# A change to a kernel

A Trainium2 kernel in raw Bass. Each change is traced through the code before it is run; then its result is given, and at the end why.

## The inputs

From the reference program:

~~~python
kernel_name = 'mk_macaron_d4_jaxref_r8_8adc66'
~~~

The reference program's inputs, by name, type and shape:

~~~text
L0_attn_x: float32 [4, 512, 128]
L0_attn_w_qkv: float32 [384, 128]
L0_attn_w_out: float32 [128, 128]
L0_attn_rel_emb: float32 [129, 8]
L0_ffn_input_patterns: float32 [1024, 128]
L0_ffn_process_input_weights: float32 [512, 1024]
L0_ffn_process_values: float32 [512, 64]
L0_ffn_output_input_weights: float32 [1024, 64]
L0_ffn_output_patterns: float32 [1024, 128]
L1_attn_Wq: float32 [128, 128]
L1_attn_Wk: float32 [128, 128]
L1_attn_Wv: float32 [128, 128]
L1_attn_Wo: float32 [128, 128]
L1_attn_Wb: float32 [128, 16]
L1_attn_bb: float32 [16]
L1_ffn_in_proj_w: float32 [384, 128]
L1_ffn_in_proj_b: float32 [384]
L1_ffn_out_proj_w: float32 [128, 128]
L1_ffn_out_proj_b: float32 [128]
L1_ffn_gate_w: float32 [8, 128]
L1_ffn_gate_b: float32 [8]
L1_ffn_expert_w: float32 [8, 128, 128]
L1_ffn_expert_b: float32 [8, 128]
L1_ffn_ln1_w: float32 [128]
L1_ffn_ln1_b: float32 [128]
L1_ffn_ln2_w: float32 [128]
L1_ffn_ln2_b: float32 [128]
L2_attn_Wqkv: float32 [384, 128]
L2_attn_Wout: float32 [128, 128]
L2_ffn_router_w: float32 [128, 8]
L2_ffn_router_b: float32 [8]
L2_ffn_w1: float32 [8, 128, 1024]
L2_ffn_b1: float32 [8, 1024]
L2_ffn_w2: float32 [8, 512, 128]
L2_ffn_b2: float32 [8, 128]
L3_attn_Wq: float32 [128, 128]
L3_attn_bq: float32 [128]
L3_attn_Wk: float32 [128, 128]
L3_attn_bk: float32 [128]
L3_attn_Wv: float32 [128, 128]
L3_attn_bv: float32 [128]
L3_attn_Wo: float32 [128, 128]
L3_attn_bo: float32 [128]
L3_ffn_wqkv: float32 [2, 128, 1536]
L3_ffn_q_scale: float32 [2, 64]
L3_ffn_k_scale: float32 [2, 64]
L3_ffn_wo: float32 [2, 512, 128]
L3_ffn_ln_g: float32 [2, 128]
L3_ffn_ln_b: float32 [2, 128]
L3_ffn_w1: float32 [2, 128, 682]
L3_ffn_b1: float32 [2, 682]
L3_ffn_w2: float32 [2, 341, 128]
L3_ffn_b2: float32 [2, 128]
~~~

## The kernel

This version passes the check below. Parts that the changes do not touch are left out, as marked.

~~~python
from contextlib import ExitStack, contextmanager
import numpy as np
import concourse.bass as bass
from concourse import mybir
F32 = mybir.dt.float32
BF16 = mybir.dt.bfloat16
I32 = mybir.dt.int32
ALU = mybir.AluOpType
ACT = mybir.ActivationFunctionType
AX = mybir.AxisListType
P = 128
B, L, D = 4, 512, 128
# ... lines 13 to 16 left out
NE = 8
# ... lines 18 to 48 left out
ROWS = [[("l1f_exp_b", NE * D)],
# ... lines 50 to 53 left out
    at, out = 0, {}
# ... lines 55 to 92 left out
class Lane:
    def __init__(self, m, notes, bank, w):
        self.at, self.w, self.n, self.parts = m.ps[:, bank, :], w, 0, []
        self.atb = m.psb[:, bank, :]
        self.spare, self.read = False, None
        self.note, self.filled, self.taken = notes, notes("filled"), notes("taken")
# ... lines 99 to 106 left out
    after, parts = stream
    total = sum(span for span, _ in parts)
    begun = 0.0
    waiting = True
    for span, engines in parts:
        if name in engines:
            for t in engines[name](eng):
                yield (begun + min(t, span)) / total
                if waiting:
                    after(eng)
                    waiting = False
        begun += span
def started(name, eng, streams):
    steps = [program(stream, name, eng) for stream in streams]
    for step in steps:
        next(step, None)
    return steps
def in_order(name, eng, streams, order, begun=None, following=None, gate=None):
    steps, ahead = begun or started(name, eng, streams), None
    for i, n in runs(order):
        if i < 0 and ahead is None:
            gate(eng)
            ahead = started(name, eng, following)
        for _ in range(n):
            next(steps[i] if i >= 0 else ahead[i + AHEAD], None)
    return ahead
AHEAD = ord("a") - ord("A")
def runs(order):
    at = 0
    while at < len(order):
        end = at + 1
        while end < len(order) and order[end].isdigit():
            end += 1
        yield ord(order[at]) - ord("a"), int(order[at + 1:end])
        at = end
def weave(name, eng, streams):
    live = []
    for i, stream in enumerate(streams):
        steps = program(stream, name, eng)
        t = next(steps, None)
        if t is not None:
            live.append([t, i, steps])
    while live:
        first = min(live, key=lambda s: (s[0], s[1]))
        t = next(first[2], None)
        if t is None:
            live.remove(first)
        else:
            first[0] = max(t, first[0])
def merge(name, eng, streams, orders, begun=None, following=None, gate=None):
    if name in orders:
        return in_order(name, eng, streams, orders[name], begun, following, gate)
    if begun is None:
        weave(name, eng, streams)
FILL = 256
FILL_AT = {"l0_ffn": 4, "l0_attn": 3, "l1_attn": 5, "l2_ffn": 5}
def fillers(nc, m, bank, n):
    out = m.ps[:, bank, L - FILL:L].rearrange("p (a b) -> p a b", b=P)
    def tensor(pe):
        for _ in range(n):
            yield 0.0
            nc.tensor.matmul(out, m.identb, m.identb.unsqueeze(1).to_broadcast([P, FILL // P, P]), start=True, stop=True)
    return [(1.0, dict(tensor=tensor))]
def slot(nc, notes, streams, orders):
    with nc.Block() as block:
        @block.tensor
        def _(pe):
            merge("tensor", pe, streams, orders)
        @block.vector
        def _(dve):
            merge("vector", dve, streams, orders)
        @block.scalar
        def _(act):
            merge("scalar", act, streams, orders)
        @block.gpsimd
        def _(pool):
            merge("gpsimd", pool, streams, orders)
        @block.sync
        def _(sp):
            merge("sync", sp, streams, orders)
# ... lines 187 to 195 stand in the diff
    return ap.rearrange("p t (h e) -> p t h e", e=HD)
def v_heads(v):
    return v[:, :, 0:9 * H].rearrange("p t (h e) -> p t h e", e=9)
def normalize(nc, m, lane, src, dst, ready=None, gain=None, shift=None, out_T=None, col_gain=None, col_shift=None):
    w = lane.w
    norm_step, pow_done, norm_ready = lane.note("norm_step"), lane.note("pow_done"), lane.note("norm_ready")
    f = lane.fills(1) if out_T is not None else None
    def vector(dve):
        yield 0.0
        n = Count()
        if ready is not None:
            dve.wait_ge(*ready)
        for t in range(NT):
            nc.vector.bn_stats(w.st6[:, t, :], src[:, t, :]).then_inc(norm_step, 1)
            n.up()
        yield 1.0
        dve.wait_ge(norm_step, n.n)
        for t in range(NT):
            nc.vector.bn_aggr(w.mv[:, t, :], w.st6[:, t, :]).then_inc(norm_step, 1)
            n.up()
        yield 1.5
        dve.wait_ge(norm_step, n.n)
        nc.vector.tensor_scalar(w.ve[:, 0:NT], w.mv[:, :, 1], EPS, None, ALU.add).then_inc(norm_step, 1)
        n.up()
        yield 3.5
        dve.wait_ge(pow_done, 1)
        for t in range(NT):
            ins = nc.vector.tensor_scalar(dst[:, t, :], src[:, t, :], w.mv[:, t, 0:1], w.rstd[:, t:t + 1],
                                          ALU.subtract, ALU.mult)
            if gain is None:
                ins.then_inc(norm_ready, 1)
            else:
                ins.then_inc(norm_step, 1)
        if gain is not None:
            yield 4.5
            dve.wait_ge(norm_step, n.up(NT))
            nc.vector.tensor_tensor(dst, dst, gain.unsqueeze(1).to_broadcast([P, NT, D]), ALU.mult).then_inc(norm_step, 1)
            yield 5.5
            dve.wait_ge(norm_step, n.up())
            nc.vector.tensor_tensor(dst, dst, shift.unsqueeze(1).to_broadcast([P, NT, D]),
                                    ALU.add).then_inc(norm_ready, NT)
    def gpsimd(pool):
        yield 2.0
        pool.wait_ge(norm_step, 2 * NT + 1)
        nc.gpsimd.tensor_tensor(w.rstd[:, 0:NT], w.ve[:, 0:NT], m.weight["neg_half"], ALU.pow).then_inc(pow_done, 1)
    def tensor(pe):
        yield 4.5 if gain is None else 7.0
        if f > 0:
            pe.wait_ge(lane.taken, f)
        for t in range(NT):
            pe.wait_ge(norm_ready, NT if gain is not None else t + 1)
            ins = nc.tensor.transpose(lane.at[:, t * P:(t + 1) * P], dst[:, t, :], m.weight["ident"])
        ins.then_inc(lane.filled, 1)
    def scalar(act):
        yield 6.0 if gain is None else 8.5
        act.wait_ge(lane.filled, f + 1)
        if col_gain is None:
            nc.scalar.copy(out_T, lane.at).then_inc(lane.taken, 1)
        else:
            nc.scalar.activation(out_T, lane.at, ACT.Identity, bias=col_shift, scale=col_gain).then_inc(lane.taken, 1)
    span = (7.0 if gain is None else 10.0) if out_T is not None else (5.0 if gain is None else 7.0)
    if out_T is None:
        lane.add(span, vector=vector, gpsimd=gpsimd)
    else:
        lane.add(span, vector=vector, gpsimd=gpsimd, tensor=tensor, scalar=scalar)
    return norm_ready
def turn_tok(nc, m, lane, src, out_T, ready):
    f = lane.fills(1)
    def tensor(pe):
        yield 0.0
        pe.wait_ge(*ready)
        if f > 0:
            pe.wait_ge(lane.taken, f)
        for t in range(NT):
            ins = nc.tensor.transpose(lane.at[:, t * P:(t + 1) * P], src[:, t, :], m.weight["ident"])
        ins.then_inc(lane.filled, 1)
    def scalar(act):
        yield 1.5
        act.wait_ge(lane.filled, f + 1)
        nc.scalar.copy(out_T, lane.at).then_inc(lane.taken, 1)
# ... lines 276 to 338 left out
        for i, (s, at) in enumerate(((0, 3), (0, 5), (1, 2))):
# ... lines 340 to 582 left out
class Ranks:
# ... lines 584 to 598 left out
    def count(self, pe, c):
        nc, w = self.nc, self.w
        pe.wait_ge(self.compared, c + 1)
        for t in range(self.chunks):
            nc.tensor.matmul(self.out[:, t:t + 1], w.before[c % 2][:, t * P:(t + 1) * P], self.m.onesb[:, 0:1],
                             start=(c == 0 and t == 0), stop=True, skip_group_check=True)
        nc.tensor.matmul(self.out[:, c:c + 1], w.tied[:, c % 2, :], self.m.onesb[:, 0:1], start=False, stop=True,
# ... lines 606 to 618 left out
    at = [banks[(f + i) % N] for i in range(CI + 3)]
# ... lines 620 to 832 left out
        at, step = unit[0][0] * NT + unit[0][1], NT if len(unit) > 1 and unit[0][1] == unit[1][1] else 1
# ... lines 834 to 2344 left out
def macaron(nc, packs, experts, stream, rel_emb, rows, masks, rope3, qk_scale, x_in, out):
    ctx = ExitStack()
    with ctx:
        def sb(name, *shape, dt=F32):
            return ctx.enter_context(nc.sbuf_tensor(name, [P, *shape], dt))[(slice(None),) * (1 + len(shape))]
# ... lines 2350 to 2353 left out
        m.x, m.y = [sb(f"x{b}", NT, D) for b in range(B)], [sb(f"y{b}", NT, D) for b in range(B)]
        m.weight, m.row_at, m.rotary = {}, {}, {}
        m.stream, m.experts = stream, experts
        hands = []
        for p in range(2):
            a = Buffers()
            a.p = p
            whole = sb(f"hand{p}", 4096 + 2048 + NT * VW + 2048)
# ... lines 2362 to 2373 left out
            a.hT = whole[:, s + 1536:s + 2048]
            a.Vs = whole[:, s:s + NT * VW].rearrange("p (t n) -> p t n", t=NT)
            a.otok2 = sb(f"otok{p}", 4 * L)
            a.otok = a.otok2.rearrange("p (c n) -> p c n", c=4)
            a.sel = sb(f"sel{p}", NT, NE)
            a.wv, a.acc = sb(f"wv{p}", CI), sb(f"acc{p}", CI)
            hands.append(a)
        m.ring = [hands[1].whole[:, i * EXPERT:(i + 1) * EXPERT] for i in range(PLACES - 1)]
        for a in hands:
            a.xs = a.whole[:, (PLACES - 1) * EXPERT:(PLACES - 1) * EXPERT + TILES * P]
        q = m.places = Buffers()
        q.tiles, q.first, q.start = sb("tiles_of", NE), sb("first_of", NE), sb("start_of", NE)
        q.expert, q.at = sb("expert_at", TILES), sb("at", NT)
        m.expert_of = [sb(f"expert_of{b}", TILES, dt=mybir.dt.int32) for b in range(B)]
        m.row_of = [sb(f"row_of{b}", NT, dt=mybir.dt.uint32) for b in range(B)]
        m.core = sb("core", 5632)
        m.ring.append(m.core[:, 3584:3584 + EXPERT])
        m.l0f = Buffers()
        m.l0f.piw = m.core[:, 0:4096]
        m.l0f.oiw = hands[1].whole[:, 4096:5120]
        m.l0f.diag = m.core[:, 4608:4864].rearrange("p (s n) -> p s n", s=2)
        s = m.pre = Buffers()
        pre = sb("pre", 7680)
        s.stkk = pre[:, 0:2048].bitcast(BF16).rearrange("p (t h n) -> p t h n", t=NT, h=H)
        s.raw = pre[:, 2048:3072].rearrange("p (t n) -> p t n", t=NT)
        s.raw_heads = pre[:, 2048:3072].rearrange("p (t s h e) -> p t s h e", t=NT, s=2, e=HD)
        s.qk = pre[:, 3072:4096].rearrange("p (t n) -> p t n", t=NT)
        s.tmp = s.rel = pre[:, 4096:6144].rearrange("p (i n) -> p i n", i=4)
        s.res = pre[:, 4096:5120].rearrange("p (t s h e) -> p t s h e", t=NT, s=2, e=HD)
        s.h = pre[:, 6144:6656].rearrange("p (t n) -> p t n", t=NT)
        s.hT, s.hT2 = pre[:, 6656:7168], pre[:, 7168:7680]
        s.sorted = pre[:, 0:TILES * D].rearrange("p (t d) -> p t d", t=TILES)
        q.over = pre[:, 2048:2080].rearrange("p (e k) -> p e k", e=NE)
        q.earlier = pre[:, 2080:2144].rearrange("p (a b) -> p a b", a=NE)
        q.begun = pre[:, 2144:2144 + TILES * (NE - 1)].rearrange("p (t e) -> p t e", t=TILES)
        q.row = pre[:, 2240:2272].rearrange("p (t e) -> p t e", t=NT)
        s.raw3 = pre[:, 0:2048].rearrange("p (s n) -> p s n", s=2)
        s.sq, s.rot = pre[:, 2048:3072], pre[:, 3072:4096]
        s.qt = pre[:, 4096:6144].rearrange("p (s n) -> p s n", s=2)
        s = m.post = Buffers()
        post = sb("post", 4096)
        s.ot = s.h = post[:, 0:512].rearrange("p (t n) -> p t n", t=NT)
        s.hT, s.oT = post[:, 512:1024], post[:, 1024:1536]
        s.gel = post[:, 1024:2560].rearrange("p (c n) -> p c n", c=NC3)
        s.gated = post[:, 2560:4096].rearrange("p (c n) -> p c n", c=NC3)
        s.sel = sb("sel_post", NT, NE)
        m.l0f.op = post[:, 2688:3712]
        def ranker(at, row, before, tied, n):
            w = Buffers()
            w.row = row
            w.before = [t.bitcast(BF16) for t in before]
            w.tied = tied.bitcast(BF16).rearrange("p (s n) -> p s n", s=2)
            w.acc, w.wv, w.ex = sb(f"acc_{at}", n), sb(f"wv_{at}", n), sb(f"ex_{at}", n)
            return w
        m.rank_pre = ranker("pre", pre[:, 5120:6144], (pre[:, 7168:7680], pre[:, 6144:6656]), pre[:, 6656:6784], CI)
        m.rank_core = ranker("core", m.core[:, 4096:4608], (m.core[:, 4864:5120], m.core[:, 5120:5376]), m.core[:, 5376:5504], CP)
        m.rank_post = ranker("post", post[:, 512:1536], (post[:, 1536:2048], post[:, 2048:2560]), post[:, 2560:2688], CI)
        work = []
        for i in range(2):
            w = Buffers()
            w.st6, w.mv, w.ve, w.rstd = sb(f"st6_{i}", NT, 6), sb(f"mv_{i}", NT, 2), sb(f"ve_{i}", NT), sb(f"rstd_{i}", NT)
            w.gp, w.gl, w.g4, w.grank = (sb(f"gp_{i}", NT, NE), sb(f"gl_{i}", NT, NE), sb(f"g4_{i}", 3 * NT),
                                         sb(f"grank_{i}", NT, NE))
            w.cmp = (pre[:, 4096:4608], post[:, 1536:2048])[i].rearrange("p (i t a b) -> p i t a b", i=2, t=NT, a=NE)
            w.rsum = sb(f"divisor_{i}", NT * H)
            work.append(w)
        m.nm, m.sums, m.rsum = sb("nm", NT * H), sb("sums", NT * H), sb("rsum", NT * H)
        m.aggv = sb("aggv", 2)
        m.ss, m.beta = sb("ss", 2, NT * 2 * H), sb("beta", NT, H)
        m.rooting = pre[:, 5120:5120 + NT * 2 * H]
        m.identb, m.negcausal, m.negblock = sb("identb", P, dt=BF16), sb("negcausal", P, dt=BF16), sb("negblock", P, dt=BF16)
        m.negwin, m.negfirst = sb("negwin", P, dt=BF16), sb("negfirst", P, dt=BF16)
        m.rotary["cos"], m.rotary["sin"] = sb("cos3", DEPTH, NT, 2, LHD), sb("sin3", DEPTH, NT, 2, LHD)
        m.EX = sb("EX", REL, dt=BF16)
        m.far = sb("far", 64, dt=BF16)
        totals = [offsets(fields)[1] for fields in LEVELS]
        shared = sb("weights13", max(totals[1], totals[3]))
        wt = [sb("weights0", totals[0]), shared[:, 0:totals[1]], sb("weights2", totals[2]), shared[:, 0:totals[3]]]
        for fields, t in zip(LEVELS, wt):
            for name, (at, n) in offsets(fields)[0].items():
# ... lines 2454 to 2462 stand in the diff
        m.sorted_out = [nc.dram_tensor(f"sorted_out{p}", [TILES * P, D], F32).ap() for p in range(2)]
        sorted_set = ctx.enter_context(nc.semaphore("sorted_set"))
        m.scattered, m.back = ctx.enter_context(nc.semaphore("scattered")), ctx.enter_context(nc.semaphore("back"))
        m.scatters, m.backs = Count(), Count()
        m.shear_parts = (nrows - 2) // (2 * P) + 1
        m.shear_set = [ctx.enter_context(nc.semaphore(f"shear{p}_set")) for p in range(2)]
        l1_loaded, l2_loaded, m.l3_loaded = (ctx.enter_context(nc.semaphore(f"{n}_loaded")) for n in ("l1", "l2", "l3"))
        neg = post[:, 0:512]
        notes = Notes(nc)
        first_in, small_in = notes("first_in"), notes("small_in")
        row_in, rope_in, emb_in = (ctx.enter_context(nc.semaphore(n)) for n in ("row_in", "rope_in", "emb_in"))
        mk = m.core[:, 0:5 * P]
        rt = pre[:, 0:2 * NT * 2 * LHD].rearrange("p (a t s e) -> p a t s e", a=2, t=NT, s=2)
        qs = pre[:, 1024:1024 + DEPTH * 2 * LHD].rearrange("p (l s e) -> p l s e", l=DEPTH, s=2)
        emb = [pre[0:REL, 1280 + i * HD:1280 + (i + 1) * HD] for i in range(3)]
        est = pre[0:REL, 1312:1376].bitcast(BF16)
        rowf = [pre[:, 1536 + i * ROW_COLS:1536 + (i + 1) * ROW_COLS] for i in range(2)]
        rowp = [pre[:, 3584 + i * 512:3584 + (i + 1) * 512].bitcast(BF16) for i in range(3)]
        with nc.Block() as block:
            @block.sync
            def _(sp):
                sp.dma_start(m.x[0], x_in[0:1].rearrange("o (t p) d -> p (o t) d", p=P)).then_inc(first_in, 16)
                sp.dma_start(wt[0], packs[0]).then_inc(first_in, 16)
                sp.dma_start(wt[1][:, 0:L0_COLS], packs[1][:, 0:L0_COLS]).then_inc(first_in, 16)
                for b in range(1, B):
                    sp.dma_start(m.x[b], x_in[b:b + 1].rearrange("o (t p) d -> p (o t) d", p=P)).then_inc(first_in, 16)
                sp.wait_ge(first_in, 16 * (B + 2))
            @block.scalar
            def _(act):
                act.dma_start(mk, masks).then_inc(small_in, 16)
                act.dma_start(emb[0], rel_emb).then_inc(emb_in, 16)
                act.dma_start(rt.rearrange("p a t s e -> p (a t s e)"), rope3).then_inc(rope_in, 16)
                act.dma_start(qs.rearrange("p l s e -> p (l s e)"),
                              qk_scale.to_broadcast([P, DEPTH * 2 * LHD])).then_inc(rope_in, 16)
# ... lines 2497 to 2502 stand in the diff
            def _(dve):
# ... lines 2504 to 2509 stand in the diff
                for i, dst in enumerate((m.identb, m.negcausal, m.negblock, m.negwin, m.negfirst)):
                    nc.vector.tensor_copy(dst[:, :], mk[:, i * P:(i + 1) * P])
        nc.clear_and_free_semaphores(notes.made)
        nc.all_engine_barrier(sem_only=True)
        def fill_shear(p):
            def sync(sp):
                body = m.shear[p][0:(nrows - 2) * RW].rearrange("(a p w) -> p a w", p=P, w=2 * RW)
                for i in range(m.shear_parts - 1):
                    yield (i + 1) / m.shear_parts
                    sp.dma_start(body[:, i, :], neg).then_inc(m.shear_set[p], 16)
                sp.dma_start(m.shear[p][(nrows - 2) * RW:nrows * RW].rearrange("(p w) -> p w", p=1),
                             neg[0:1, :]).then_inc(m.shear_set[p], 16)
            return [(1.0, dict(sync=sync))]
        def split_rows(notes):
            row_step, row_moved = notes("row_step"), notes("row_moved")
            def vector(dve):
                yield 0.35
                dve.wait_ge(row_in, 16 * len(ROWS))
                nc.vector.tensor_copy(rowp[0], rowf[0]).then_inc(row_step, 1)
                yield 0.4
                dve.wait_ge(row_step, 1)
                nc.vector.tensor_tensor(rowf[1], rowf[0], rowp[0], ALU.subtract).then_inc(row_step, 1)
                yield 0.45
                dve.wait_ge(row_step, 2)
                nc.vector.tensor_copy(rowp[1], rowf[1]).then_inc(row_step, 1)
                yield 0.5
                dve.wait_ge(row_step, 3)
                nc.vector.tensor_tensor(rowf[0], rowf[1], rowp[1], ALU.subtract).then_inc(row_step, 1)
                yield 0.55
                dve.wait_ge(row_step, 4)
                nc.vector.tensor_copy(rowp[2], rowf[0]).then_inc(row_step, 1)
            def sync(sp):
                yield 0.0
                sp.dma_start(wt[1][:, L0_COLS:], packs[1][:, L0_COLS:]).then_inc(l1_loaded, 16)
                sp.dma_start(wt[2], packs[2]).then_inc(l2_loaded, 16)
                for i, fields in enumerate(ROWS):
                    n = offsets(fields)[1]
                    sp.dma_start(rowf[0][32 * i:32 * i + 1, 0:n], rows[i:i + 1, 0:n]).then_inc(row_in, 16)
                yield 0.6
                sp.wait_ge(row_step, 5)
                for i in range(len(ROWS)):
                    for k in range(3):
                        sp.dma_start(m.rowparts[32 * i + k:32 * i + k + 1, :],
                                     rowp[k][32 * i:32 * i + 1, :]).then_inc(row_moved, 16)
                yield 1.0
                sp.wait_ge(row_moved, 16 * 3 * len(ROWS))
            return [(1.0, dict(vector=vector, sync=sync))]
        def make_tables(notes):
            emb_step, emb_turned = notes("emb_step"), notes("emb_turned")
            def tensor(pe):
                yield 0.3
                pe.wait_ge(emb_step, 2 * 6 + 2)
                nc.tensor.transpose(m.psb[:, 4, 0:REL], est, m.identb[0:REL, 0:REL]).then_inc(emb_turned, 1)
            def vector(dve):
                n = Count()
                yield 0.05
                dve.wait_ge(emb_in, 16)
                for part, blocks in enumerate(((0, 2, 4), (1, 3), (5,))):
                    yield 0.05 + 0.05 * part
                    for base in (0, 64):
                        for i in blocks:
                            nc.vector.tensor_copy(est[:, base + HD * i:base + HD * (i + 1)], emb[part]).then_inc(emb_step, 1)
                            n.up()
                    dve.wait_ge(emb_step, n.n)
                    if part < 2:
                        nc.vector.tensor_tensor(emb[part + 1], emb[part], est[:, HD * blocks[0]:HD * (blocks[0] + 1)],
                                                ALU.subtract).then_inc(emb_step, 1)
                        dve.wait_ge(emb_step, n.up())
                yield 0.35
                dve.wait_ge(emb_turned, 1)
                nc.vector.tensor_copy(m.EX, m.psb[:, 4, 0:REL])
                dve.wait_ge(rope_in, 32)
                hl = LHD // 2
                for l in range(DEPTH):
                    yield 0.4 + 0.2 * l
                    nc.vector.tensor_tensor(m.rotary["cos"][:, l], rt[:, 0],
                                            qs[:, l].unsqueeze(1).to_broadcast([P, NT, 2, LHD]), ALU.mult)
                    for a, b in ((0, hl), (hl, 0)):
                        yield 0.5 + 0.2 * l
                        nc.vector.tensor_tensor(m.rotary["sin"][:, l, :, :, a:a + hl], rt[:, 1, :, :, a:a + hl],
# ... lines 2590 to 2601 left out
        def streams_of(k, notes, before, ends):
            streams = []
            if 0 <= k < len(units):
                sub, b = units[k]
                parts, ends.core, ends.left = SUBS[sub][2](nc, m, notes, hands[k % 2], b, SUBS[sub][4], before)
# ... lines 2607 to 2610 left out
            if k + 1 < len(units):
                sub, b = units[k + 1]
                lane = Lane(m, notes, 6, work[0])
# ... lines 2614 to 2618 left out
            if k >= 1:
                sub, b = units[k - 1]
                lane = Lane(m, notes, 7, work[1])
                ends.post = finished = SUBS[sub][3](nc, m, lane, hands[(k - 1) % 2], b, SUBS[sub][4])
                ends.read = reading(lane, finished)
                if sub == len(SUBS) - 1:
                    stored = notes("stored")
# ... lines 2626 to 2657 left out
            if k == 0:
                streams.append((nothing, split_rows(notes)))
            if k == 1:
                streams.append((nothing, make_tables(notes)))
# ... lines 2662 to 2684 left out
        for k in range(-1, first):
            notes = Notes(nc)
            slot(nc, notes, streams_of(k, notes, Ends(), Ends()), ORDERS[SLOT_ORDERS[k]] if k in SLOT_ORDERS else {})
# ... lines 2688 to 2690 left out
        slots, before = [], Ends()
# ... lines 2692 to 2758 left out
def lay_out(g, c):
# ... lines 2760 to 2806 left out
    rows = np.zeros((len(ROWS), ROW_COLS), np.float32)
    for i, fields in enumerate(ROWS):
# ... lines 2809 to 2831 left out
~~~

## The check

Each version is built for the chip and then run in the instruction-level simulator with its race detector on. The run must end, and the outputs must be finite and agree with the reference within bounds. A version can fail by a data race, a semaphore race, a deadlock, NaN or inf, wrong values, a read of memory that it has not written, or a refusal by the build. The simulator fills memory that was never written with NaN and refuses most reads of bytes that still belong to an earlier tile.

## Change 1, to the kernel above

~~~diff
--- before.py
+++ after.py
@@ -187,9 +187,9 @@
     nc.clear_and_free_semaphores(notes.made)
     nc.all_engine_barrier(sem_only=True)
 def add_row(nc, m, out, name, a=0, b=None, **kw):
-    p, at, n = m.row_at[name]
+    i, at, n = m.row_at[name]
     b = n if b is None else b
-    return nc.tensor.matmul(out, m.onesb[p:p + 3, :], m.rowparts[p:p + 3, at + a:at + b], start=False, stop=True, **kw)
+    return nc.tensor.matmul(out, m.three[:, i, :], m.rowparts[:, at + a:at + b], start=False, stop=True, **kw)
 def bank(m, i, n=512):
     return m.ps[:, i, 0:n]
 def heads8(ap):
@@ -2454,9 +2454,10 @@
                 m.weight[name] = t[:, at:at + n]
         m.rowparts = sb("rowparts", ROW_COLS, dt=BF16)
         m.onesb = sb("onesb", P, dt=BF16)
+        m.three = sb("three", len(ROWS), P, dt=BF16)
         for i, fields in enumerate(ROWS):
             for name, (at, n) in offsets(fields)[0].items():
-                m.row_at[name] = (32 * i, at, n)
+                m.row_at[name] = (i, at, n)
         nrows = NT * H * P + 2
         m.shear = [nc.dram_tensor(f"shear{p}", [nrows * RW], F32).ap() for p in range(2)]
         m.sorted_in = nc.dram_tensor("sorted_in", [TILES * P, D], F32).ap()
@@ -2497,6 +2498,7 @@
             @block.gpsimd
             def _(pool):
                 nc.gpsimd.memset(neg, -NEG)
+                nc.gpsimd.memset(m.rowparts, 0.0)
                 for a in hands:
                     nc.gpsimd.memset(a.whole[:, 0:4096], 0.0)
             @block.vector
@@ -2504,6 +2506,9 @@
                 nc.vector.memset(rowf[0], 0.0)
                 nc.vector.memset(est, 0.0)
                 nc.vector.memset(m.onesb, 1.0)
+                nc.vector.memset(m.three, 0.0)
+                for i in range(len(ROWS)):
+                    nc.vector.memset(m.three[32 * i:32 * i + 3, i, :], 1.0)
                 nc.vector.memset(m.far[:, 0:32], -NEG)
                 nc.vector.memset(m.far[:, 32:64], 0.0)
                 dve.wait_ge(small_in, 16)
~~~

### Trace

1. The diff, hunk by hunk.
 - `add_row`: `row_at` now holds an index `i`. The stationary operand becomes `m.three[:, i, :]` and the moving operand `m.rowparts[:, at + a:at + b]`, both on 128 partitions instead of 3.
 - Allocation: a new SBUF tensor `three`, `len(ROWS)` x 128 in BF16. `m.row_at[name]` becomes `(i, at, n)`.
 - Pool set-up: `memset(m.rowparts, 0.0)`.
 - Vector set-up: `memset(m.three, 0.0)`, then for each i a memset of 1.0 on partitions 32i to 32i+2, plane i. No semaphore is touched.

2. Arithmetic of `add_row`. For i = 0 the old product summed rowparts rows 0, 1 and 2. The new one sums 128 rows with weight 1 on rows 0 to 2 and 0 elsewhere. For i = 1 the ones are on rows 32 to 34, and a fourth row would use 96 to 98, inside 128. The slices match the DMA destination `m.rowparts[32 * i + k:32 * i + k + 1, :]`, k = 0..2. The values agree if every other row is finite.

3. Are the other rows written? Rows such as 3 to 31 are never a DMA destination. The Pool memset covers them all, and the other list rows receive finite BF16 parts. `rowf[0]` is zeroed before short rows are loaded, so their tails are finite. NaN times zero does not arise.

4. Could the Pool memset collide with the DMAs into rowparts? The memset is in the first block, which is closed before any slot begins. The DMAs are issued in `split_rows` at k = 0, after `sp.wait_ge(row_step, 5)`, and end under `sp.wait_ge(row_moved, 16 * 3 * len(ROWS))`. That wait covers all rows, so a wider read needs no further count. The call sites of `add_row` are left out. Within the set-up block nobody else touches rowparts.

5. Operand legality. Stationary is [128, 128] BF16 and moving is [128, b - a] BF16, both starting at partition 0. Output columns and partitions are as before: 128 columns of `onesb` against 128 of `three`. `start=False` is unchanged, so bank bits behave as before. Vector memsets at start partitions 0, 32, 64 and possibly 96 write SBUF and have no tensor inputs, so the two-input quadrant hang does not apply.

6. Space. `three` costs 256 bytes per list row, at most 1 KiB per partition. The weight totals are in left-out lines, so the sum cannot be formed.

7. Other users of `row_at`: none printed apart from `add_row`. Left-out lines might unpack it, and nothing rests on that here.

8. Neighbours on the Vector queue:
 `nc.vector.memset(m.three, 0.0)`
 `nc.vector.memset(m.three[32 * i:32 * i + 3, i, :], 1.0)`
 The first writes partitions 0 to 127 of all planes. For i = 0 the second writes partitions 0 to 2, columns 0 to 127, inside the first write. The first has no `then_inc`, and no `wait_ge` stands between. Does anything order the two completions? The first `dve.wait_ge` after them is on `small_in`, a DMA count.

9. For i = 1 the start quadrant changes from 0 to 1. The Trainium skill's Vector engine page models such an instruction as held until earlier Vector instructions finish. For i = 0 both start in quadrant 0 and that model does not hold the second. The same page describes the drain as a start-to-start gap and not a visibility fence, measured for a read after a write. It does not say that two overlapping writes without a wait are safe.

10. How does the surrounding code treat such pairs? In `split_rows`, each dependent Vector step is separated by `row_step`. In `normalize`, the in-place steps wait on `norm_step`. The two memsets of `m.far` are disjoint, 0:32 and 32:64. The repeated filler matmuls overwrite one region without waits, but those are TensorE, whose matmuls complete in program order. The printed Vector code shows no overlapping unsynchronised writes, so this pair is new in kind.

11. Weighing. The arithmetic, initialisation, DMA ordering and operand forms close. What remains open is the write-after-write on `m.three`, first of all plane 0, partitions 0 to 2, which is met in the first block on every schedule. If the detector takes queue order on Vector as enough for two writes, the version passes, since the final bytes would be right. If it demands a semaphore, as the waits around dependent Vector steps suggest, it reports a data race at the first 1.0 memset. The forecast leans narrowly to the race.

Verdict before the run: it fails with a data race (chance of passing: 45 in 100).

### Result

The version failed with a data race.

~~~text
RaceCondition: Single-core race (core 0)
WRITE(three) without proper synchronization with prior op WRITE(three) which is DVE instruction #4, but this WRITE is only synchronized with DVE instructions through #0.
Prior Instruction I-78 : DVE Memset out=[dt.uint32@three_set:[[192, 128], [1, 192]]] mode=Const constant=0 
Current Instruction I-79 : DVE Memset out=[dt.bfloat16@three_set:[[384, 3], [1, 128]]] mode=Const constant=16256 
~~~

## Trying a fix

Step 8 found this pair. I-78, DVE instruction #4, is the zero memset of `three`: 192 uint32 words on 128 partitions. I-79 writes 3 partitions by 128 BF16 with Vector synchronized only through #0. The repair must make the 1.0 memsets wait for the zeroing to complete.

~~~diff
--- before.py
+++ after.py
@@ -2471,5 +2471,5 @@
         neg = post[:, 0:512]
         notes = Notes(nc)
-        first_in, small_in = notes("first_in"), notes("small_in")
+        first_in, small_in, three_zeroed = notes("first_in"), notes("small_in"), notes("three_zeroed")
         row_in, rope_in, emb_in = (ctx.enter_context(nc.semaphore(n)) for n in ("row_in", "rope_in", "emb_in"))
         mk = m.core[:, 0:5 * P]
@@ -2507,5 +2507,6 @@
                 nc.vector.memset(est, 0.0)
                 nc.vector.memset(m.onesb, 1.0)
-                nc.vector.memset(m.three, 0.0)
+                nc.vector.memset(m.three, 0.0).then_inc(three_zeroed, 1)
+                dve.wait_ge(three_zeroed, 1)
                 for i in range(len(ROWS)):
                     nc.vector.memset(m.three[32 * i:32 * i + 3, i, :], 1.0)
~~~

The zero memset increments `three_zeroed` on completion, and Vector waits for 1 before any 1.0 memset, so all three overlaps are ordered. The 1.0 memsets are mutually disjoint. The semaphore has one increment and one wait and is freed with `notes.made`. Remaining risks are a left-out user of `row_at`, the SBUF total, and a hidden reader of the wider `rowparts` range. Set-up and slot ordering make the last unlikely. Chance of passing: 87 in 100.

The patched version passed the check.

The run confirms that ordering the zero memset before the 1.0 memsets clears the race, though the patched version was not run on a chip. The patch cures the fault and keeps the whole change.

## Why change 1 failed

The deciding rule comes from the message: the race detector does not take queue order alone as ordering two overlapping Vector writes. Before the change, `nc.vector.memset(m.onesb, 1.0)` filled the operand in one write, so there was no pair to order.

Harm on a chip is not settled. The Trainium skill's Vector engine page measures stale same-engine reads after writes; its held-instruction model holds the i = 1 write but not i = 0.

The trace in hindsight. The forecast was right, by a narrow margin. Step 8 decided it by finding the missing increment and wait between the two memsets, and step 11 named the very pair, plane 0 and partitions 0 to 2.

The result settles the doubt left in step 11: the detector does not accept Vector queue order for two overlapping writes. The message's 192 uint32 also fixes `len(ROWS)` at three, so `three` takes 768 bytes per partition and the possible start at partition 96 in steps 2 and 5 does not occur. Steps 4, 6 and 7 rested partly on left-out lines; the patched version, which keeps the wider operands and the Pool memset, shows no fault there in the simulator.

To carry over. When a change clears a whole buffer and then writes part of it on the Vector engine, check that something orders the clear's completion before the first overlapping write, such as an increment on the clear and a wait, because this checker does not take queue order as enough.
